# A change to a kernel

A Trainium2 kernel in Tile for eight cores. Each change is traced through the code before it is run; then its result is given, and at the end why.

## The inputs

From the reference program:

~~~python
kernel_name = 'mk_adaln_ffn_d2_seqx_r8_e472f6'
~~~

The reference program's inputs, by name, type and shape, before any split over the cores:

~~~text
x: bfloat16 [32, 128, 128]
cond_1024: bfloat16 [32, 128]
L0_cond_gate_w: bfloat16 [384, 4]
L0_cond_gate_b: bfloat16 [4]
L0_cond_time_w: bfloat16 [128, 8]
L0_cond_time_b: bfloat16 [8]
L0_cond_ew1: bfloat16 [4, 128, 512]
L0_cond_eb1: bfloat16 [4, 512]
L0_cond_ew2: bfloat16 [4, 512, 128]
L0_cond_eb2: bfloat16 [4, 128]
L0_cond_sw1: bfloat16 [128, 512]
L0_cond_sb1: bfloat16 [512]
L0_cond_sw2: bfloat16 [512, 128]
L0_cond_sb2: bfloat16 [128]
L0_ffn_w_router: bfloat16 [128, 8]
L0_ffn_w_gating: bfloat16 [128, 8]
L0_ffn_w_gate: bfloat16 [8, 128, 512]
L0_ffn_w_up: bfloat16 [8, 128, 512]
L0_ffn_w_down: bfloat16 [8, 512, 128]
L1_cond_W_router: bfloat16 [8, 256]
L1_cond_router_bias: bfloat16 [8]
L1_cond_s_w1: bfloat16 [2, 256, 128]
L1_cond_s_w3: bfloat16 [2, 256, 128]
L1_cond_s_w2: bfloat16 [2, 128, 256]
L1_cond_r_w1: bfloat16 [8, 128, 128]
L1_cond_r_w2: bfloat16 [8, 128, 128]
L1_ffn_U1: bfloat16 [128, 32]
L1_ffn_V1: bfloat16 [32, 512]
L1_ffn_b1: bfloat16 [512]
L1_ffn_U2: bfloat16 [512, 32]
L1_ffn_V2: bfloat16 [32, 128]
L1_ffn_b2: bfloat16 [128]
~~~

## The kernel

This version passes the check below.

~~~python
import numpy as np
import ml_dtypes
import concourse.bass as bass
from concourse import mybir
BF = mybir.dt.bfloat16
F32 = mybir.dt.float32
ACT = mybir.ActivationFunctionType
OP = mybir.AluOpType
AX = mybir.AxisListType
ET = mybir.EngineType
SHARD = ("core_a", "core_b", "hbm")
NB, L, D, F, E0, E1 = 4, 128, 128, 512, 4, 8
HD, WR = 42, 84
GROUPS = [(0, 2), (2, 2)]
def input_shard_spec():
    return {"x": (SHARD, None, None), "cond_1024": (SHARD, None)}
def kernel(tc, ins, outs):
    nc = tc.nc
    ins = {k: v[tuple(slice(None) for _ in v.shape)] for k, v in ins.items()}
    out = outs[0][:, :, :]
    V, S, PE, GP, SY = nc.vector, nc.scalar, nc.tensor, nc.gpsimd, nc.sync
    cst = np.zeros((128, 128 + 3), np.float32)
    cst[:, :128] = np.eye(128)
    cst[:HD, 128] = 1.0
    cst[HD:WR, 129] = 1.0
    cst[WR:, 130] = 1.0
    cst_d = nc.inline_tensor(cst.astype(ml_dtypes.bfloat16), name="ident_seg")
    with (
        tc.sbuf_pool(name="wp", bufs=1) as wp,
        tc.sbuf_pool(name="sp", bufs=2) as sp,
        tc.psum_pool(name="pm", bufs=5) as pm,
        tc.psum_pool(name="pa", bufs=2) as pa,
        tc.psum_pool(name="ps", bufs=1) as psm,
        tc.manual_schedule(engines={ET.PE, ET.Activation, ET.DVE, ET.SP, ET.Pool}),
        nc.allow_low_precision(reason="bf16 matmul operands"),
        nc.allow_non_contiguous_dma(reason="small rows"),
    ):
        def mm_tile(shape, dt=F32):
            return pm.tile(shape, dt, name="mm", tag="mm")
        def sm_tile(shape, dt=F32):
            return psm.tile(shape, dt, name="sm", tag="sm")
        def wt(shape, dt, name):
            return wp.tile(shape, dt, name=name)
        xt = wt([128, NB, D], BF, "xt")
        SY.dma_start(out=xt[:], in_=ins["x"].rearrange("b l d -> l b d"))
        cs = wt([128, 131], BF, "cs")
        S.dma_start(out=cs[:], in_=cst_d[:])
        ident, seg = cs[:, 0:128], cs[:, 128:131]
        bTb = wt([128, 6, 4], BF, "bTb")
        rows = wt([25, 128], BF, "rows")
        S.dma_start(out=bTb[:, 4, :], in_=ins["L0_cond_sb1"].rearrange("(p c) -> p c", c=4))
        S.dma_start(out=rows[0:4, :], in_=ins["cond_1024"])
        S.dma_start(out=rows[9:25, :], in_=ins["L1_cond_W_router"].rearrange("e (h d) -> (e h) d", h=2))
        S.dma_start(out=bTb[:, 0:4, :], in_=ins["L0_cond_eb1"].rearrange("e (p c) -> p e c", c=4))
        S.dma_start(out=rows[4:8, :], in_=ins["L0_cond_eb2"])
        S.dma_start(out=rows[8:9, :], in_=ins["L0_cond_sb2"].unsqueeze(0))
        w1a = wt([128, 5, F], BF, "w1a")
        w2a = wt([128, 5, 4, D], BF, "w2a")
        w1 = {e: w1a[:, e, :] for e in range(5)}
        w2 = {e: w2a[:, e] for e in range(5)}
        def load_w1(e, n=1):
            if e == 4:
                SY.dma_start(out=w1a[:, 4, :], in_=ins["L0_cond_sw1"])
            else:
                SY.dma_start(out=w1a[:, e:e + n, :], in_=ins["L0_cond_ew1"][e:e + n].rearrange("e d f -> d e f"))
        def load_w2(e, n=1):
            if e == 4:
                SY.dma_start(out=w2a[:, 4], in_=ins["L0_cond_sw2"].rearrange("(p c) d -> p c d", c=4))
            else:
                SY.dma_start(out=w2a[:, e:e + n], in_=ins["L0_cond_ew2"][e:e + n].rearrange("e (p c) d -> p e c d", c=4))
        gw = wt([128, 3, 4], BF, "gw")
        GP.dma_start(out=gw[:], in_=ins["L0_cond_gate_w"].rearrange("(s d) e -> d s e", s=3))
        tw = wt([128, 8], BF, "tw")
        GP.dma_start(out=tw[:], in_=ins["L0_cond_time_w"])
        gtb = wt([128, 20], BF, "gtb")
        GP.dma_start(out=gtb[:, 0:4], in_=ins["L0_cond_gate_b"].partition_broadcast(128))
        GP.dma_start(out=gtb[:, 4:12], in_=ins["L0_cond_time_b"].partition_broadcast(128))
        wrg = wt([128, 2, 8], BF, "wrg")
        GP.dma_start(out=wrg[:, 0, :], in_=ins["L0_ffn_w_router"])
        GP.dma_start(out=wrg[:, 1, :], in_=ins["L0_ffn_w_gating"])
        GP.dma_start(out=gtb[:, 12:20], in_=ins["L1_cond_router_bias"].partition_broadcast(128))
        GP.dma_start(out=bTb[:, 5, :], in_=ins["L1_ffn_b1"].rearrange("(p c) -> p c", c=4))
        u1 = wt([128, 32], BF, "u1")
        GP.dma_start(out=u1[:], in_=ins["L1_ffn_U1"])
        u2 = wt([128, 4, 32], BF, "u2")
        GP.dma_start(out=u2[:], in_=ins["L1_ffn_U2"].rearrange("(p c) r -> p c r", c=4))
        v2 = wt([32, 128], BF, "v2")
        GP.dma_start(out=v2[:], in_=ins["L1_ffn_V2"])
        v1 = wt([128, F], BF, "v1")
        for j in range(4):
            GP.dma_start(out=v1[32 * j:32 * j + 32, :], in_=ins["L1_ffn_V1"])
        b2b = wt([128, 128], BF, "b2b")
        GP.dma_start(out=b2b[:], in_=ins["L1_ffn_b2"].partition_broadcast(128))
        load_w1(4)
        load_w1(0)
        load_w1(3)
        load_w1(1, 2)
        load_w2(4)
        load_w2(0)
        load_w2(3)
        load_w2(1, 2)
        wga = wt([128, E1, F], BF, "wga")
        wua = wt([128, E1, F], BF, "wua")
        wda = wt([128, E1, 4, D], BF, "wda")
        wg = [wga[:, e, :] for e in range(E1)]
        wu = [wua[:, e, :] for e in range(E1)]
        wd = [wda[:, e] for e in range(E1)]
        def load_g(e):
            SY.dma_start(out=wga[:, e:e + 2, :], in_=ins["L0_ffn_w_gate"][e:e + 2].rearrange("e d f -> d e f"))
        def load_u(e):
            SY.dma_start(out=wua[:, e:e + 2, :], in_=ins["L0_ffn_w_up"][e:e + 2].rearrange("e d f -> d e f"))
        def load_d(e):
            SY.dma_start(out=wda[:, e:e + 2], in_=ins["L0_ffn_w_down"][e:e + 2].rearrange("e (p c) d -> p e c d", c=4))
        rw1 = wt([128, 8, D], BF, "rw1")
        sw13 = wt([128, 2, 4, D], BF, "sw13")
        rw2 = wt([128, 8, 128], BF, "rw2")
        sw2 = wt([128, 2, 256], BF, "sw2")
        load_g(0)
        load_u(0)
        SY.dma_start(out=rw1[:], in_=ins["L1_cond_r_w1"].rearrange("e f d -> (e f) d").rearrange("(p j) d -> p j d", j=8))
        SY.dma_start(out=sw13[:, 0], in_=ins["L1_cond_s_w1"].rearrange("e f d -> (e f) d").rearrange("(p j) d -> p j d", j=4))
        SY.dma_start(out=sw13[:, 1], in_=ins["L1_cond_s_w3"].rearrange("e f d -> (e f) d").rearrange("(p j) d -> p j d", j=4))
        load_d(0)
        load_g(2)
        load_u(2)
        load_d(2)
        SY.dma_start(out=rw2[:], in_=ins["L1_cond_r_w2"].rearrange("e d f -> d e f"))
        SY.dma_start(out=sw2[:], in_=ins["L1_cond_s_w2"].rearrange("e d f -> d e f"))
        for e in (4, 6):
            load_g(e)
            load_u(e)
            load_d(e)
        def ch(w, c):
            return w.rearrange("d (p c) -> d c p", c=4)[:, c, :]
        ones = wt([128, 128], F32, "ones")
        V.memset(ones[:], 1.0)
        warm = wt([128, 1], F32, "warm")
        S.activation(out=warm[:], in_=ones[:, 0:1], func=ACT.Gelu_apprx_tanh)
        xps = mm_tile([128, NB, 128], BF)
        for b in range(NB):
            PE.transpose(xps[:, b, :], xt[:, b, :], ident)
        xT = wt([128, NB, L], BF, "xT")
        V.tensor_copy(out=xT[:, 0:2, :], in_=xps[:, 0:2, :])
        S.activation(out=xT[:, 2:4, :], in_=xps[:, 2:4, :], func=ACT.Copy)
        agg = sm_tile([128, 3, NB])
        for b in range(NB):
            PE.matmul(agg[:, :, b], lhsT=xt[:, b, :], rhs=seg, start=True, stop=True, skip_group_check=True)
        bT = wt([128, 6, 4], F32, "bT")
        V.tensor_copy(out=bT[:, 4, :], in_=bTb[:, 4, :])
        aggs = wt([128, 3, NB], F32, "aggs")
        V.tensor_copy(out=aggs[:], in_=agg[:])
        acc_c = pa.tile([128, NB, L], F32, name="acc", tag="acc")
        hA = {e: wt([128, 4, NB, L], BF, f"hA{e}") for e in range(5)}
        def a_up(e, c):
            lo = HD if e == 2 else 0
            p = mm_tile([128, NB, L - lo])
            PE.matmul(p[:], lhsT=ch(w1[e], c), rhs=xT[:, :, lo:L], start=True, stop=True)
            S.activation(out=hA[e][:, c, :, lo:L], in_=p[:], func=ACT.Gelu_apprx_tanh, bias=bT[:, e, c:c + 1])
        def a_scale(e):
            lo = HD if e == 2 else 0
            for b in range(NB):
                V.tensor_scalar(out=hA[e][:, :, b, lo:L], in0=hA[e][:, :, b, lo:L], scalar1=wbe[:, b, e:e + 1], scalar2=None, op0=OP.mult)
        def a_down(e, c):
            for lo, hi in {1: [(0, HD), (WR, L)], 2: [(HD, L)]}.get(e, [(0, L)]):
                PE.matmul(acc_c[:, :, lo:hi], lhsT=w2[e][:, c, :], rhs=hA[e][:, c, :, lo:hi], start=e == 4 and c == 0,
                          stop=e == 2 and c == 3, skip_group_check=True)
        for c in range(4):
            a_up(4, c)
        rps = sm_tile([128, 25], BF)
        PE.transpose(rps[:, 0:25], rows[:], ident[0:25, 0:25])
        rT = wt([128, 25], F32, "rT")
        V.tensor_copy(out=rT[:], in_=rps[:, 0:25])
        condT, eb2T, sb2T = rT[:, 0:4], rT[:, 4:8], rT[:, 8:9]
        wrx = rT[:, 9:25].rearrange("p (e h) -> p h e", h=2)
        V.tensor_copy(out=bT[:, 0:4, :], in_=bTb[:, 0:4, :])
        th = wt([128, 4], F32, "th")
        S.activation(out=th[:], in_=condT, func=ACT.Tanh, scale=0.5)
        gws = wt([128, 3, 4], F32, "gws")
        V.tensor_scalar(out=gws[:, 0:2, :], in0=gw[:, 1:3, :], scalar1=1.0 / 86, scalar2=None, op0=OP.mult)
        V.tensor_tensor(out=gws[:, 2, :], in0=gws[:, 0, :], in1=gws[:, 1, :], op=OP.add)
        V.scalar_tensor_tensor(out=gws[:], in0=gw[:, 0, :].unsqueeze(1).to_broadcast([128, 3, 4]), scalar=1.0 / 128, in1=gws[:], op0=OP.mult, op1=OP.add)
        prod = wt([128, 64 + 48], F32, "prod")
        V.tensor_tensor(
            out=prod[:, 64:112].rearrange("p (s b e) -> p s b e", s=3, b=4),
            in0=aggs.unsqueeze(3).to_broadcast([128, 3, 4, 4]), in1=gws.unsqueeze(2).to_broadcast([128, 3, 4, 4]), op=OP.mult)
        bpr = wt([128, 48], F32, "bpr")
        V.tensor_scalar(out=bpr[:, 0:32].rearrange("p (b k) -> p b k", k=8), in0=gtb[:, 4:12].unsqueeze(1).to_broadcast([128, 4, 8]),
                        scalar1=1.0 / 128, scalar2=None, op0=OP.mult)
        V.tensor_scalar(out=bpr[:, 32:48].rearrange("p (b k) -> p b k", k=4), in0=gtb[:, 0:4].unsqueeze(1).to_broadcast([128, 4, 4]),
                        scalar1=1.0 / 128, scalar2=None, op0=OP.mult)
        sc = wt([128, 4], F32, "sc")
        V.scalar_tensor_tensor(out=sc[:], in0=th[:], scalar=1.0, in1=condT, op0=OP.add, op1=OP.mult)
        V.scalar_tensor_tensor(
            out=prod[:, 0:32].rearrange("p (b k) -> p b k", k=8),
            in0=sc.unsqueeze(2).to_broadcast([128, 4, 8]), scalar=0.5, in1=tw.unsqueeze(1).to_broadcast([128, 4, 8]), op0=OP.mult, op1=OP.mult)
        a_up(0, 0)
        lps = sm_tile([128, 48])
        PE.matmul(lps[:, 32:48], lhsT=ones[:], rhs=bpr[:, 32:48], start=True, stop=False, skip_group_check=True)
        for s in range(3):
            PE.matmul(lps[:, 32:48], lhsT=ones[:], rhs=prod[:, 64 + 16 * s:80 + 16 * s], start=False, stop=s == 2, skip_group_check=True)
        PE.matmul(lps[:, 0:32], lhsT=ones[:], rhs=bpr[:, 0:32], start=True, stop=False, skip_group_check=True)
        PE.matmul(lps[:, 0:32], lhsT=ones[:], rhs=prod[:, 0:32], start=False, stop=True, skip_group_check=True)
        lg = wt([128, 48], F32, "lg")
        V.tensor_copy(out=lg[:], in_=lps[:])
        md = lg[:, 0:32].rearrange("p (b k) -> p b k", k=8)
        g4 = wt([128, 4, 4], F32, "g4")
        V.scalar_tensor_tensor(out=g4[:], in0=md[:, :, 0:4], scalar=1.0, in1=lg[:, 32:48].rearrange("p (b e) -> p b e", e=4), op0=OP.add, op1=OP.mult)
        V.tensor_tensor(out=g4[:], in0=g4[:], in1=md[:, :, 4:8], op=OP.add)
        for c in range(1, 4):
            a_up(0, c)
        def exp_parts(shape, tag, power):
            t = sp.tile(shape, F32, name=tag + "t", tag=tag + "t")
            r = sp.tile(shape, F32, name=tag + "r", tag=tag + "r")
            def on_act(src):
                S.activation(out=t[:], in_=src, func=ACT.Tanh, scale=0.5 / power)
            def on_dve(dst):
                V.tensor_scalar(out=r[:], in0=t[:], scalar1=-1.0, scalar2=1.0, op0=OP.mult, op1=OP.add)
                V.reciprocal(out=r[:], in_=r[:])
                V.scalar_tensor_tensor(out=r[:], in0=t[:], scalar=1.0, in1=r[:], op0=OP.add, op1=OP.mult)
                k = power
                while k > 1:
                    V.tensor_tensor(out=dst if k == 2 else r[:], in0=r[:], in1=r[:], op=OP.mult)
                    k //= 2
            return on_act, on_dve
        S4 = [128, 4, 4]
        m1 = wt([128, 4], F32, "m1")
        V.tensor_reduce(out=m1[:], in_=g4[:], axis=AX.X, op=OP.max)
        gd = wt(S4, F32, "gd")
        V.tensor_tensor(out=gd[:], in0=g4[:], in1=m1.unsqueeze(2).to_broadcast(S4), op=OP.subtract)
        a_up(3, 0)
        ex_act, ex_dve = exp_parts(S4, "ge", 2)
        ex_act(gd[:])
        a_up(3, 1)
        gq = wt(S4, F32, "gq")
        V.tensor_scalar(out=gq[:], in0=gd[:], scalar1=0.0, scalar2=-3.0e38, op0=OP.is_ge, op1=OP.mult)
        V.tensor_tensor(out=gq[:], in0=gq[:], in1=gd[:], op=OP.add)
        m2 = wt([128, 4], F32, "m2")
        V.tensor_reduce(out=m2[:], in_=gq[:], axis=AX.X, op=OP.max)
        sel = wt(S4, F32, "sel")
        V.tensor_tensor(out=sel[:], in0=gd[:], in1=m2.unsqueeze(2).to_broadcast(S4), op=OP.is_ge)
        ex = wt(S4, F32, "ex")
        ex_dve(ex[:])
        z = wt([128, 2, 4], F32, "z")
        V.tensor_tensor(out=sel[:], in0=sel[:], in1=ex[:], op=OP.mult)
        V.tensor_reduce(out=z[:, 0, :], in_=ex[:], axis=AX.X, op=OP.add)
        V.tensor_reduce(out=z[:, 1, :], in_=sel[:], axis=AX.X, op=OP.add)
        V.scalar_tensor_tensor(out=z[:, 0, :], in0=z[:, 0, :], scalar=1e-8, in1=z[:, 1, :], op0=OP.mult, op1=OP.add)
        V.reciprocal(out=z[:, 0, :], in_=z[:, 0, :])
        wbe = wt(S4, F32, "wbe")
        V.tensor_tensor(out=wbe[:], in0=sel[:], in1=z[:, 0, :].unsqueeze(2).to_broadcast(S4), op=OP.mult)
        a_up(3, 2)
        a_up(3, 3)
        a_scale(0)
        for c in range(4):
            a_up(1, c)
            a_down(4, c)
        a_scale(3)
        for c in range(4):
            a_up(2, c)
            a_down(0, c)
        pb = wt(S4, F32, "pb")
        V.tensor_tensor(out=pb[:], in0=wbe[:], in1=eb2T.unsqueeze(1).to_broadcast(S4), op=OP.mult)
        cb = wt([128, 4, 3], F32, "cb")
        V.tensor_reduce(out=cb[:, :, 2], in_=pb[:], axis=AX.X, op=OP.add)
        V.tensor_scalar(out=cb[:, :, 2], in0=cb[:, :, 2], scalar1=sb2T, scalar2=None, op0=OP.add)
        V.tensor_tensor(out=cb[:, :, 0], in0=cb[:, :, 2], in1=pb[:, :, 2], op=OP.subtract)
        V.tensor_tensor(out=cb[:, :, 1], in0=cb[:, :, 2], in1=pb[:, :, 1], op=OP.subtract)
        a_scale(1)
        wrgf = wt([128, 16], F32, "wrgf")
        V.tensor_copy(out=wrgf[:, 0:8], in_=wrg[:, 0, :])
        V.tensor_scalar(out=wrgf[:, 8:16], in0=wrg[:, 1, :], scalar1=10.0, scalar2=None, op0=OP.mult)
        wrxf = wt([128, 8], F32, "wrxf")
        V.tensor_copy(out=wrxf[:], in_=wrx[:, 0, :])
        V.tensor_copy(out=bT[:, 5, :], in_=bTb[:, 5, :])
        V.tensor_tensor(
            out=prod[:, 32:64].rearrange("p (b k) -> p b k", k=8),
            in0=condT.unsqueeze(2).to_broadcast([128, 4, 8]), in1=wrx[:, 1, :].unsqueeze(1).to_broadcast([128, 4, 8]), op=OP.mult)
        a_scale(2)
        for e in (3, 1, 2):
            for c in range(4):
                a_down(e, c)
        rw1T = wt([128, 8, 16, 8], BF, "rw1T")
        sw13T = wt([128, 2, 4, 32, 4], BF, "sw13T")
        ru = wt([128, 12, 32], BF, "ru")
        u2T = wt([32, 4, 128], BF, "u2T")
        uv = wt([128, 4, 128], BF, "uv")
        def prep_r(i):
            p = mm_tile([128, 4, 128], BF)
            for j in range(4):
                PE.transpose(p[:, j, :], rw1[:, 4 * i + j, :], ident)
            S.activation(out=rw1T.rearrange("d e p j -> d j (e p)")[:, 4 * i:4 * i + 4, :], in_=p[:], func=ACT.Copy)
        def prep_s(i):
            p = mm_tile([128, 4, 128], BF)
            for j in range(4):
                PE.transpose(p[:, j, :], sw13[:, i, j, :], ident)
            S.activation(out=sw13T[:, i].rearrange("d k p j -> d j (k p)"), in_=p[:], func=ACT.Copy)
        def prep_u():
            p = mm_tile([128, 12, 32])
            for e in range(8):
                PE.matmul(p[:, e, :], lhsT=rw2[:, e, :], rhs=u1[:], start=True, stop=True, skip_group_check=True)
            for e in range(4):
                PE.matmul(p[:, 8 + e, :], lhsT=sw2[:, e // 2, 128 * (e % 2):128 * (e % 2) + 128], rhs=u1[:], start=True, stop=True, skip_group_check=True)
            S.activation(out=ru[:, 0:8, :], in_=p[:, 0:8, :], func=ACT.Copy, scale=0.25)
            S.activation(out=ru[:, 8:12, :], in_=p[:, 8:12, :], func=ACT.Copy, scale=0.125)
        def prep_t():
            p = mm_tile([32, 4, 128], BF)
            for c in range(4):
                PE.transpose(p[:, c, :], u2[:, c, :], ident)
            S.activation(out=u2T[:], in_=p[:], func=ACT.Copy)
        def prep_v():
            p = mm_tile([128, 4, 128])
            for c in range(4):
                PE.matmul(p[:, c, :], lhsT=u2T[:, c, :], rhs=v2[:], start=True, stop=True, skip_group_check=True)
            S.activation(out=uv[:], in_=p[:], func=ACT.Copy)
        def rw1c(e):
            return rw1T[:, e].rearrange("d p j -> d (p j)")
        def sw13c(i, k):
            return sw13T[:, i, k].rearrange("d p j -> d (p j)")
        N = 256
        c32 = wt([128, NB, L], F32, "c32")
        cT = wt([128, NB, L], BF, "cT")
        for b0 in (0, 2):
            a = acc_c[:, b0:b0 + 2]
            V.tensor_tensor(
                out=c32[:, b0:b0 + 2, 0:126].rearrange("p b (s l) -> p b s l", s=3),
                in0=a[:, :, 0:126].rearrange("p b (s l) -> p b s l", s=3),
                in1=cb[:, b0:b0 + 2].unsqueeze(3).to_broadcast([128, 2, 3, 42]), op=OP.add)
            V.tensor_tensor(out=c32[:, b0:b0 + 2, 126:128], in0=a[:, :, 126:128], in1=cb[:, b0:b0 + 2, 2:3].to_broadcast([128, 2, 2]), op=OP.add)
            S.activation(out=cT[:, b0:b0 + 2], in_=c32[:, b0:b0 + 2], func=ACT.Copy)
        lp = sm_tile([128, NB * 2, 8])
        for b in range(NB):
            PE.matmul(lp[:, 2 * b:2 * b + 2, :], lhsT=c32[:, b, :], rhs=wrgf[:], start=True, stop=True, skip_group_check=True)
        cTg = [cT[:, 2 * g:2 * g + 2].rearrange("p b l -> p (b l)") for g in range(2)]
        sgs, hs, csc = {}, {}, {}
        def b_gate(i):
            g, e, c0 = i // 16, i % 16 // 2, i % 2 * 2
            p = mm_tile([128, 2, N])
            for j in range(2):
                PE.matmul(p[:, j, :], lhsT=ch(wg[e], c0 + j), rhs=cTg[g], start=True, stop=True, skip_group_check=True)
            sgs[i] = sp.tile([128, 2, N], BF, name="sg", tag="sg", bufs=LEAD + 3)
            S.activation(out=sgs[i][:], in_=p[:], func=ACT.Silu)
        def b_bcast(k, direct):
            g, e = k // 4, k % 4 * 2
            p = mm_tile([128, 2, 2, L])
            for j in range(2):
                for b in range(2):
                    PE.matmul(p[:, j, b, :], lhsT=cw[:, 2 * g + b, e + j:e + j + 1].to_broadcast([128, 128]), rhs=ident, start=True, stop=True, skip_group_check=True)
            t = csc[k] = sp.tile([128, 2, N], BF, name="csc", tag="csc", bufs=3)
            pv = p.rearrange("p e b l -> p e (b l)")
            cv = cTg[g].unsqueeze(1).to_broadcast([128, 2, N])
            if direct:
                V.tensor_tensor(out=t[:], in0=pv, in1=cv, op=OP.mult)
            else:
                s = sp.tile([128, 2, N], BF, name="cwb", tag="cwb")
                S.activation(out=s[:], in_=pv, func=ACT.Copy)
                GP.tensor_tensor(out=t[:], in0=s[:], in1=cv, op=OP.mult)
        def b_up(i):
            e, c0 = i % 16 // 2, i % 2 * 2
            p = mm_tile([128, 2, N])
            for j in range(2):
                PE.matmul(p[:, j, :], lhsT=ch(wu[e], c0 + j), rhs=csc[i // 4][:, e % 2, :], start=True, stop=True, skip_group_check=True)
            hs[i] = sp.tile([128, 2, N], BF, name="hB", tag="hB", bufs=4)
            V.tensor_tensor(out=hs[i][:], in0=p[:], in1=sgs[i][:], op=OP.mult)
        accs = {}
        def b_down(i):
            g, e, c0 = i // 16, i % 16 // 2, i % 2 * 2
            if i % 16 == 0:
                accs[g] = pa.tile([128, N], F32, name="acc", tag="acc")
            for j in range(2):
                PE.matmul(accs[g][:], lhsT=wd[e][:, c0 + j, :], rhs=hs[i][:, j, :], start=i % 16 == 0 and j == 0, stop=i % 16 == 15 and j == 1)
        LEAD = 8
        k = NB * 2
        m = wt([128, k], F32, "rm")
        V.tensor_reduce(out=m[:], in_=lp[:], axis=AX.X, op=OP.max)
        d = wt([128, k, 8], F32, "rd")
        V.tensor_tensor(out=d[:], in0=lp[:], in1=m.unsqueeze(2).to_broadcast([128, k, 8]), op=OP.subtract)
        b_gate(0)
        b_gate(1)
        rx_act, rx_dve = exp_parts([128, k, 8], "rx", 8)
        rx_act(d[:])
        e_ = wt([128, NB, 2, 8], F32, "re")
        rx_dve(e_.rearrange("p b h e -> p (b h) e"))
        p_ = wt([128, NB, 8], F32, "rp")
        V.tensor_tensor(out=p_[:], in0=e_[:, :, 0, :], in1=e_[:, :, 1, :], op=OP.mult)
        z2 = wt([128, NB, 2], F32, "rz")
        V.tensor_reduce(out=z2[:], in_=e_[:], axis=AX.X, op=OP.add)
        s_ = wt([128, NB], F32, "rs")
        V.tensor_reduce(out=s_[:], in_=p_[:], axis=AX.X, op=OP.add)
        q_ = wt([128, NB], F32, "rq")
        V.scalar_tensor_tensor(out=q_[:], in0=z2[:, :, 0], scalar=1e-9, in1=z2[:, :, 1], op0=OP.mult, op1=OP.mult)
        V.tensor_tensor(out=s_[:], in0=s_[:], in1=q_[:], op=OP.add)
        V.reciprocal(out=s_[:], in_=s_[:])
        cw = wt([128, NB, 8], BF, "cw")
        V.tensor_tensor(out=cw[:], in0=p_[:], in1=s_.unsqueeze(2).to_broadcast([128, NB, 8]), op=OP.mult)
        prep_r(0)
        b_gate(2)
        b_gate(3)
        prep_r(1)
        b_gate(4)
        b_gate(5)
        prep_s(0)
        b_gate(6)
        b_gate(7)
        b_bcast(0, True)
        b_bcast(1, True)
        x1, x1b, hr, gates, gdt, PT, hD = {}, {}, {}, {}, {}, {}, {}
        def c_x1(g):
            xv = xT[:, 2 * g:2 * g + 2, :].rearrange("p b l -> p (b l)")
            x1b[g] = wt([128, N], BF, f"x1b{g}")
            V.tensor_tensor(out=x1b[g][:], in0=accs[g][:], in1=xv, op=OP.add)
            x1[g] = wt([128, N], F32, f"x1{g}")
            V.tensor_tensor(out=x1[g][:], in0=accs[g][:], in1=xv, op=OP.add)
            hr[g] = wt([128, 12, N], BF, f"hr{g}")
        def c_route(g):
            shp = [128, 2, 8]
            f = lambda nm, sh=shp: wt(sh, F32, f"{nm}{g}")
            t, q, s, se, mx, mk = f("rt"), f("rqq"), f("rss"), f("rse"), f("rmx"), f("rmk")
            dn, hh, aa = f("rdn", [128, 2]), f("rhh", [128, 2]), f("raa", [128, 2])
            st = {}
            gates[g] = s
            def logits():
                lp = st["lp"] = sm_tile([128, 2, 8])
                for b in range(2):
                    PE.matmul(lp[:, b, :], lhsT=ones[:], rhs=prod[:, 32 + 8 * (2 * g + b):40 + 8 * (2 * g + b)], start=True, stop=False, skip_group_check=True)
                    PE.matmul(lp[:, b, :], lhsT=x1[g][:, b * L:(b + 1) * L], rhs=wrxf[:], start=False, stop=True, skip_group_check=True)
            yield logits
            yield lambda: S.activation(out=t[:], in_=st["lp"][:], func=ACT.Tanh, scale=0.25)
            yield lambda: V.tensor_tensor(out=q[:], in0=t[:], in1=t[:], op=OP.mult)
            yield lambda: V.tensor_scalar(out=q[:], in0=q[:], scalar1=2.0, scalar2=2.0, op0=OP.mult, op1=OP.add)
            yield lambda: V.reciprocal(out=q[:], in_=q[:])
            yield lambda: V.scalar_tensor_tensor(out=q[:], in0=t[:], scalar=1.0, in1=q[:], op0=OP.add, op1=OP.mult)
            yield lambda: V.scalar_tensor_tensor(out=s[:], in0=t[:], scalar=1.0, in1=q[:], op0=OP.add, op1=OP.mult)
            yield lambda: V.tensor_tensor(out=se[:], in0=s[:], in1=gtb[:, 12:20].unsqueeze(1).to_broadcast(shp), op=OP.add)
            for b in range(2):
                yield lambda b=b: V.max(out=mx[:, b, :], in_=se[:, b, :])
            for b in range(2):
                yield lambda b=b: V.scalar_tensor_tensor(out=mk[:, b, :], in0=se[:, b, :], scalar=mx[:, b, 1:2], in1=s[:, b, :], op0=OP.is_ge, op1=OP.mult,
                                                         accum_out=dn[:, b:b + 1])
            yield lambda: V.tensor_scalar(out=hh[:], in0=dn[:], scalar1=1e-9, scalar2=0.5, op0=OP.is_le, op1=OP.mult)
            yield lambda: V.tensor_scalar(out=aa[:], in0=dn[:], scalar1=1e-9, scalar2=None, op0=OP.add)
            yield lambda: V.reciprocal(out=aa[:], in_=aa[:])
            yield lambda: V.scalar_tensor_tensor(out=aa[:], in0=dn[:], scalar=1e-9, in1=aa[:], op0=OP.is_gt, op1=OP.mult)
            for b in range(2):
                yield lambda b=b: V.tensor_scalar(out=s[:, b, :], in0=s[:, b, :], scalar1=aa[:, b:b + 1], scalar2=hh[:, b:b + 1], op0=OP.mult, op1=OP.add)
            for b in range(2):
                yield lambda b=b: V.scalar_tensor_tensor(out=s[:, b, :], in0=se[:, b, :], scalar=mx[:, b, 1:2], in1=s[:, b, :], op0=OP.is_ge, op1=OP.mult)
        def c_shared(g, i, silu):
            a, b = mm_tile([128, 2, N]), mm_tile([128, 2, N])
            for m_, p in ((0, a), (1, b)):
                for j in range(2):
                    PE.matmul(p[:, j, :], lhsT=sw13c(m_, 2 * i + j), rhs=x1b[g][:], start=True, stop=True, skip_group_check=True)
            t = sp.tile([128, 2, N], BF, name="cth", tag="cth")
            o = hr[g][:, 8 + 2 * i:10 + 2 * i, :]
            if silu:
                S.activation(out=t[:], in_=a[:], func=ACT.Silu)
                V.tensor_tensor(out=o, in0=b[:], in1=t[:], op=OP.mult)
            else:
                S.activation(out=t[:], in_=a[:], func=ACT.Tanh, scale=0.5)
                u = sp.tile([128, 2, N], BF, name="cus", tag="cus")
                V.scalar_tensor_tensor(out=u[:], in0=t[:], scalar=1.0, in1=a[:], op0=OP.add, op1=OP.mult)
                V.scalar_tensor_tensor(out=o, in0=b[:], scalar=0.5, in1=u[:], op0=OP.mult, op1=OP.mult)
        def c_routed(g, i):
            p = mm_tile([128, 2, N])
            for j in range(2):
                PE.matmul(p[:, j, :], lhsT=rw1c(2 * i + j), rhs=x1b[g][:], start=True, stop=True, skip_group_check=True)
            S.activation(out=hr[g][:, 2 * i:2 * i + 2, :], in_=p[:], func=ACT.Gelu)
        def c_down(g, b):
            p = mm_tile([128, 12, 32])
            for k in (8, 9, 10, 11, 0, 1, 2, 3, 4, 5, 6, 7):
                PE.matmul(p[:, k, :], lhsT=hr[g][:, k, b * L:(b + 1) * L], rhs=ru[:, k, :], start=True, stop=True, skip_group_check=True)
            t = gdt[g, b] = sp.tile([128, 12, 32], BF, name="gdt", tag="gdt", bufs=4)
            S.activation(out=t[:, 8:12, :], in_=p[:, 8:12, :], func=ACT.Copy)
            V.tensor_tensor(out=t[:, 0:8, :], in0=p[:, 0:8, :], in1=gates[g][:, b, :].unsqueeze(2).to_broadcast([128, 8, 32]), op=OP.mult)
        def c_turn(g):
            p = mm_tile([128, N])
            for b in range(2):
                for k, q in enumerate((2, 0, 1)):
                    PE.matmul(p[:, b * L:(b + 1) * L], lhsT=gdt[g, b][:, 4 * q:4 * q + 4, :].rearrange("p e r -> p (e r)"), rhs=ident,
                              start=k == 0, stop=k == 2, skip_group_check=True)
            PT[g] = wt([128, N], BF, f"PT{g}")
            V.tensor_copy(out=PT[g][:], in_=p[:])
        def d_hidden(g, c):
            p = mm_tile([128, N])
            PE.matmul(p[:], lhsT=ch(v1, c), rhs=PT[g][:], start=True, stop=True)
            if c == 0:
                hD[g] = wt([128, 4, N], BF, f"hD{g}")
            S.activation(out=hD[g][:, c, :], in_=p[:], func=ACT.Gelu_apprx_tanh, bias=bT[:, 5, c:c + 1])
        o = {}
        def d_out(g):
            p = mm_tile([128, 2, 128])
            two = lambda a, j: a.rearrange("p (t j) -> p j t", j=2)[:, j, :]
            for j in range(2):
                PE.matmul(p[:, j, :], lhsT=two(x1b[g], j), rhs=ident, start=True, stop=False, skip_group_check=True)
                for c in range(4):
                    PE.matmul(p[:, j, :], lhsT=two(hD[g][:, c, :], j), rhs=uv[:, c, :], start=False, stop=c == 3, skip_group_check=True)
            o[g] = wt([128, 2, 128], BF, f"o{g}")
            V.tensor_tensor(out=o[g][:], in0=p[:], in1=b2b.unsqueeze(1).to_broadcast([128, 2, 128]), op=OP.add)
        side = {}
        def at(i, *fs):
            side.setdefault(i, []).extend(fs)
        at(2, lambda: prep_s(1))
        at(4, prep_u)
        at(6, prep_t)
        at(8, prep_v)
        for i in range(32):
            if i + LEAD < 32:
                b_gate(i + LEAD)
            if i % 4 == 1 and 2 <= i // 4 + 2 < 8:
                b_bcast(i // 4 + 2, False)
            b_up(i)
            if i >= 2:
                b_down(i - 2)
            if i == 18:
                c_x1(0)
                route0 = list(c_route(0))
                step = 0
            if i >= 19:
                n = 2 if i < 22 else 2
                for fn in route0[step:step + n]:
                    fn()
                step += n
            if i == 20:
                c_shared(0, 0, True)
            if i == 22:
                c_shared(0, 1, True)
            if i in (24, 25, 26, 27):
                c_routed(0, i - 24)
            for fn in side.get(i, []):
                fn()
        b_down(30)
        b_down(31)
        for fn in route0[step:]:
            fn()
        c_x1(1)
        c_down(0, 0)
        c_down(0, 1)
        c_shared(1, 0, False)
        c_shared(1, 1, False)
        route1 = list(c_route(1))
        for fn in route1:
            fn()
        c_turn(0)
        for i in range(4):
            c_routed(1, i)
        for c in range(4):
            d_hidden(0, c)
        for b in range(2):
            c_down(1, b)
        d_out(0)
        c_turn(1)
        for c in range(4):
            d_hidden(1, c)
        d_out(1)
        ev = [wt([128, 8, 2 * 128], BF, f"ev{g}") for g in range(2)]
        with tc.collective(replica_groups=[list(range(8))], shared_outs=[ev[0][:], ev[1][:]], sems=2) as cc:
            inc = [cc.remote_dma_broadcast_einops(ev[g][:], o[g].rearrange("p j d -> p (j d)"), remote_sem=cc.sems[g], repeat="R p f -> S p R f") for g in range(2)]
            for g in range(2):
                cc.wait_inc(cc.sems[g], inc[g], acquire=[ev[g][:]])
        ov = out.rearrange("(r b) l d -> r (b l) d", b=NB)
        for g in range(2):
            SY.dma_start(out=ov[:, 256 * g:256 * g + 256, :].rearrange("r (p j) d -> p r (j d)", j=2), in_=ev[g][:])
~~~

## The check

Each version is built for the chip and then run in the instruction-level simulator with its race detector on. The run must end, and the outputs must be finite and agree with the reference within bounds. A version can fail by a data race, a semaphore race, a deadlock, NaN or inf, wrong values, a read of memory that it has not written, or a refusal by the build. The simulator fills memory that was never written with NaN and refuses most reads of bytes that still belong to an earlier tile. Tile gives a tile its slot at its first write; tiles of one tag take their slots in the order in which the code first writes them, while other ready work may be reordered; a deadlock over slots is found when the kernel is built.

## Change 1, to the kernel above

~~~diff
--- before.py
+++ after.py
@@ -46,14 +46,15 @@
         cs = wt([128, 131], BF, "cs")
         S.dma_start(out=cs[:], in_=cst_d[:])
         ident, seg = cs[:, 0:128], cs[:, 128:131]
-        bTb = wt([128, 6, 4], BF, "bTb")
-        rows = wt([25, 128], BF, "rows")
-        S.dma_start(out=bTb[:, 4, :], in_=ins["L0_cond_sb1"].rearrange("(p c) -> p c", c=4))
-        S.dma_start(out=rows[0:4, :], in_=ins["cond_1024"])
-        S.dma_start(out=rows[9:25, :], in_=ins["L1_cond_W_router"].rearrange("e (h d) -> (e h) d", h=2))
-        S.dma_start(out=bTb[:, 0:4, :], in_=ins["L0_cond_eb1"].rearrange("e (p c) -> p e c", c=4))
-        S.dma_start(out=rows[4:8, :], in_=ins["L0_cond_eb2"])
-        S.dma_start(out=rows[8:9, :], in_=ins["L0_cond_sb2"].unsqueeze(0))
+        ones = wt([128, 128], F32, "ones")
+        V.memset(ones[:], 1.0)
+        warm = wt([128, 1], F32, "warm")
+        S.activation(out=warm[:], in_=ones[:, 0:1], func=ACT.Gelu_apprx_tanh)
+        bTb = wt([128, 5, 4], BF, "bTb")
+        bT = wt([128, 5, 4], F32, "bT")
+        colb = wt([128, 9], BF, "colb")
+        condT = colb[:, 0:4]
+        rows = wt([16, 128], BF, "rows")
         w1a = wt([128, 5, F], BF, "w1a")
         w2a = wt([128, 5, 4, D], BF, "w2a")
         w1 = {e: w1a[:, e, :] for e in range(5)}
@@ -68,6 +69,16 @@
                 SY.dma_start(out=w2a[:, 4], in_=ins["L0_cond_sw2"].rearrange("(p c) d -> p c d", c=4))
             else:
                 SY.dma_start(out=w2a[:, e:e + n], in_=ins["L0_cond_ew2"][e:e + n].rearrange("e (p c) d -> p e c d", c=4))
+        load_w1(0)
+        SY.dma_start(out=bTb[:, 0:4, :], in_=ins["L0_cond_eb1"].rearrange("e (p c) -> p e c", c=4))
+        SY.dma_start(out=colb[:, 0:4], in_=ins["cond_1024"].rearrange("b d -> d b"))
+        load_w1(3)
+        load_w1(1, 2)
+        load_w1(4)
+        load_w2(0)
+        load_w2(3)
+        load_w2(1, 2)
+        load_w2(4)
         gw = wt([128, 3, 4], BF, "gw")
         GP.dma_start(out=gw[:], in_=ins["L0_cond_gate_w"].rearrange("(s d) e -> d s e", s=3))
         tw = wt([128, 8], BF, "tw")
@@ -75,11 +86,14 @@
         gtb = wt([128, 20], BF, "gtb")
         GP.dma_start(out=gtb[:, 0:4], in_=ins["L0_cond_gate_b"].partition_broadcast(128))
         GP.dma_start(out=gtb[:, 4:12], in_=ins["L0_cond_time_b"].partition_broadcast(128))
+        GP.dma_start(out=bTb[:, 4, :], in_=ins["L0_cond_sb1"].rearrange("(p c) -> p c", c=4))
+        GP.dma_start(out=colb[:, 4:8], in_=ins["L0_cond_eb2"].rearrange("b d -> d b"))
+        GP.dma_start(out=colb[:, 8:9], in_=ins["L0_cond_sb2"].unsqueeze(1))
         wrg = wt([128, 2, 8], BF, "wrg")
         GP.dma_start(out=wrg[:, 0, :], in_=ins["L0_ffn_w_router"])
         GP.dma_start(out=wrg[:, 1, :], in_=ins["L0_ffn_w_gating"])
+        GP.dma_start(out=rows[:], in_=ins["L1_cond_W_router"].rearrange("e (h d) -> (e h) d", h=2))
         GP.dma_start(out=gtb[:, 12:20], in_=ins["L1_cond_router_bias"].partition_broadcast(128))
-        GP.dma_start(out=bTb[:, 5, :], in_=ins["L1_ffn_b1"].rearrange("(p c) -> p c", c=4))
         u1 = wt([128, 32], BF, "u1")
         GP.dma_start(out=u1[:], in_=ins["L1_ffn_U1"])
         u2 = wt([128, 4, 32], BF, "u2")
@@ -91,14 +105,13 @@
             GP.dma_start(out=v1[32 * j:32 * j + 32, :], in_=ins["L1_ffn_V1"])
         b2b = wt([128, 128], BF, "b2b")
         GP.dma_start(out=b2b[:], in_=ins["L1_ffn_b2"].partition_broadcast(128))
-        load_w1(4)
-        load_w1(0)
-        load_w1(3)
-        load_w1(1, 2)
-        load_w2(4)
-        load_w2(0)
-        load_w2(3)
-        load_w2(1, 2)
+        bz = wt([128, 2, 128], BF, "bz")
+        V.memset(bz[:], 0.0)
+        pick = wt([128, 2, 256], BF, "pick")
+        V.memset(pick[:], 0.0)
+        for j in range(2):
+            V.memset(pick[32 * j:32 * j + 1, j, :], 1.0)
+            GP.dma_start(out=bz[32 * j:32 * j + 1], in_=ins["L1_ffn_b1"].rearrange("(p k j) -> j k p", k=2, j=2)[j:j + 1])
         wga = wt([128, E1, F], BF, "wga")
         wua = wt([128, E1, F], BF, "wua")
         wda = wt([128, E1, 4, D], BF, "wda")
@@ -132,10 +145,6 @@
             load_d(e)
         def ch(w, c):
             return w.rearrange("d (p c) -> d c p", c=4)[:, c, :]
-        ones = wt([128, 128], F32, "ones")
-        V.memset(ones[:], 1.0)
-        warm = wt([128, 1], F32, "warm")
-        S.activation(out=warm[:], in_=ones[:, 0:1], func=ACT.Gelu_apprx_tanh)
         xps = mm_tile([128, NB, 128], BF)
         for b in range(NB):
             PE.transpose(xps[:, b, :], xt[:, b, :], ident)
@@ -145,8 +154,7 @@
         agg = sm_tile([128, 3, NB])
         for b in range(NB):
             PE.matmul(agg[:, :, b], lhsT=xt[:, b, :], rhs=seg, start=True, stop=True, skip_group_check=True)
-        bT = wt([128, 6, 4], F32, "bT")
-        V.tensor_copy(out=bT[:, 4, :], in_=bTb[:, 4, :])
+        V.tensor_copy(out=bT[:, 0:4, :], in_=bTb[:, 0:4, :])
         aggs = wt([128, 3, NB], F32, "aggs")
         V.tensor_copy(out=aggs[:], in_=agg[:])
         acc_c = pa.tile([128, NB, L], F32, name="acc", tag="acc")
@@ -162,19 +170,14 @@
                 V.tensor_scalar(out=hA[e][:, :, b, lo:L], in0=hA[e][:, :, b, lo:L], scalar1=wbe[:, b, e:e + 1], scalar2=None, op0=OP.mult)
         def a_down(e, c):
             for lo, hi in {1: [(0, HD), (WR, L)], 2: [(HD, L)]}.get(e, [(0, L)]):
-                PE.matmul(acc_c[:, :, lo:hi], lhsT=w2[e][:, c, :], rhs=hA[e][:, c, :, lo:hi], start=e == 4 and c == 0,
-                          stop=e == 2 and c == 3, skip_group_check=True)
-        for c in range(4):
-            a_up(4, c)
-        rps = sm_tile([128, 25], BF)
-        PE.transpose(rps[:, 0:25], rows[:], ident[0:25, 0:25])
-        rT = wt([128, 25], F32, "rT")
-        V.tensor_copy(out=rT[:], in_=rps[:, 0:25])
-        condT, eb2T, sb2T = rT[:, 0:4], rT[:, 4:8], rT[:, 8:9]
-        wrx = rT[:, 9:25].rearrange("p (e h) -> p h e", h=2)
-        V.tensor_copy(out=bT[:, 0:4, :], in_=bTb[:, 0:4, :])
+                PE.matmul(acc_c[:, :, lo:hi], lhsT=w2[e][:, c, :], rhs=hA[e][:, c, :, lo:hi], start=e == 0 and c == 0,
+                          stop=e == 4 and c == 3, skip_group_check=True)
+        for c in range(2):
+            a_up(0, c)
         th = wt([128, 4], F32, "th")
         S.activation(out=th[:], in_=condT, func=ACT.Tanh, scale=0.5)
+        for c in range(2, 4):
+            a_up(0, c)
         gws = wt([128, 3, 4], F32, "gws")
         V.tensor_scalar(out=gws[:, 0:2, :], in0=gw[:, 1:3, :], scalar1=1.0 / 86, scalar2=None, op0=OP.mult)
         V.tensor_tensor(out=gws[:, 2, :], in0=gws[:, 0, :], in1=gws[:, 1, :], op=OP.add)
@@ -193,7 +196,8 @@
         V.scalar_tensor_tensor(
             out=prod[:, 0:32].rearrange("p (b k) -> p b k", k=8),
             in0=sc.unsqueeze(2).to_broadcast([128, 4, 8]), scalar=0.5, in1=tw.unsqueeze(1).to_broadcast([128, 4, 8]), op0=OP.mult, op1=OP.mult)
-        a_up(0, 0)
+        for c in range(2):
+            a_up(3, c)
         lps = sm_tile([128, 48])
         PE.matmul(lps[:, 32:48], lhsT=ones[:], rhs=bpr[:, 32:48], start=True, stop=False, skip_group_check=True)
         for s in range(3):
@@ -206,8 +210,7 @@
         g4 = wt([128, 4, 4], F32, "g4")
         V.scalar_tensor_tensor(out=g4[:], in0=md[:, :, 0:4], scalar=1.0, in1=lg[:, 32:48].rearrange("p (b e) -> p b e", e=4), op0=OP.add, op1=OP.mult)
         V.tensor_tensor(out=g4[:], in0=g4[:], in1=md[:, :, 4:8], op=OP.add)
-        for c in range(1, 4):
-            a_up(0, c)
+        a_up(3, 2)
         def exp_parts(shape, tag, power):
             t = sp.tile(shape, F32, name=tag + "t", tag=tag + "t")
             r = sp.tile(shape, F32, name=tag + "r", tag=tag + "r")
@@ -227,10 +230,10 @@
         V.tensor_reduce(out=m1[:], in_=g4[:], axis=AX.X, op=OP.max)
         gd = wt(S4, F32, "gd")
         V.tensor_tensor(out=gd[:], in0=g4[:], in1=m1.unsqueeze(2).to_broadcast(S4), op=OP.subtract)
-        a_up(3, 0)
+        a_up(3, 3)
         ex_act, ex_dve = exp_parts(S4, "ge", 2)
         ex_act(gd[:])
-        a_up(3, 1)
+        a_up(1, 0)
         gq = wt(S4, F32, "gq")
         V.tensor_scalar(out=gq[:], in0=gd[:], scalar1=0.0, scalar2=-3.0e38, op0=OP.is_ge, op1=OP.mult)
         V.tensor_tensor(out=gq[:], in0=gq[:], in1=gd[:], op=OP.add)
@@ -248,35 +251,42 @@
         V.reciprocal(out=z[:, 0, :], in_=z[:, 0, :])
         wbe = wt(S4, F32, "wbe")
         V.tensor_tensor(out=wbe[:], in0=sel[:], in1=z[:, 0, :].unsqueeze(2).to_broadcast(S4), op=OP.mult)
-        a_up(3, 2)
-        a_up(3, 3)
         a_scale(0)
-        for c in range(4):
+        for c in range(1, 4):
             a_up(1, c)
-            a_down(4, c)
         a_scale(3)
+        rps = sm_tile([128, 16], BF)
+        PE.transpose(rps[:], rows[:], ident[0:16, 0:16])
+        rT = wt([128, 16], F32, "rT")
+        V.tensor_copy(out=rT[:], in_=rps[:])
+        wrx = rT.rearrange("p (e h) -> p h e", h=2)
+        V.tensor_copy(out=bT[:, 4, :], in_=bTb[:, 4, :])
         for c in range(4):
             a_up(2, c)
             a_down(0, c)
+        a_scale(1)
+        eb2T, sb2T = colb[:, 4:8], colb[:, 8:9]
         pb = wt(S4, F32, "pb")
         V.tensor_tensor(out=pb[:], in0=wbe[:], in1=eb2T.unsqueeze(1).to_broadcast(S4), op=OP.mult)
+        wrgf = wt([128, 16], F32, "wrgf")
+        V.tensor_copy(out=wrgf[:, 0:8], in_=wrg[:, 0, :])
         cb = wt([128, 4, 3], F32, "cb")
         V.tensor_reduce(out=cb[:, :, 2], in_=pb[:], axis=AX.X, op=OP.add)
-        V.tensor_scalar(out=cb[:, :, 2], in0=cb[:, :, 2], scalar1=sb2T, scalar2=None, op0=OP.add)
+        V.tensor_scalar(out=wrgf[:, 8:16], in0=wrg[:, 1, :], scalar1=10.0, scalar2=None, op0=OP.mult)
+        V.tensor_tensor(out=cb[:, :, 2], in0=cb[:, :, 2], in1=sb2T.to_broadcast([128, 4]), op=OP.add)
+        wrxf = wt([128, 8], F32, "wrxf")
+        V.tensor_copy(out=wrxf[:], in_=wrx[:, 0, :])
         V.tensor_tensor(out=cb[:, :, 0], in0=cb[:, :, 2], in1=pb[:, :, 2], op=OP.subtract)
         V.tensor_tensor(out=cb[:, :, 1], in0=cb[:, :, 2], in1=pb[:, :, 1], op=OP.subtract)
-        a_scale(1)
-        wrgf = wt([128, 16], F32, "wrgf")
-        V.tensor_copy(out=wrgf[:, 0:8], in_=wrg[:, 0, :])
-        V.tensor_scalar(out=wrgf[:, 8:16], in0=wrg[:, 1, :], scalar1=10.0, scalar2=None, op0=OP.mult)
-        wrxf = wt([128, 8], F32, "wrxf")
-        V.tensor_copy(out=wrxf[:], in_=wrx[:, 0, :])
-        V.tensor_copy(out=bT[:, 5, :], in_=bTb[:, 5, :])
+        a_scale(2)
+        for c in range(4):
+            a_up(4, c)
+            a_down(3, c)
         V.tensor_tensor(
             out=prod[:, 32:64].rearrange("p (b k) -> p b k", k=8),
             in0=condT.unsqueeze(2).to_broadcast([128, 4, 8]), in1=wrx[:, 1, :].unsqueeze(1).to_broadcast([128, 4, 8]), op=OP.mult)
-        a_scale(2)
-        for e in (3, 1, 2):
+        S.activation(out=warm[:], in_=ones[:, 0:1], func=ACT.Silu)
+        for e in (1, 2, 4):
             for c in range(4):
                 a_down(e, c)
         rw1T = wt([128, 8, 16, 8], BF, "rw1T")
@@ -326,7 +336,7 @@
                 in0=a[:, :, 0:126].rearrange("p b (s l) -> p b s l", s=3),
                 in1=cb[:, b0:b0 + 2].unsqueeze(3).to_broadcast([128, 2, 3, 42]), op=OP.add)
             V.tensor_tensor(out=c32[:, b0:b0 + 2, 126:128], in0=a[:, :, 126:128], in1=cb[:, b0:b0 + 2, 2:3].to_broadcast([128, 2, 2]), op=OP.add)
-            S.activation(out=cT[:, b0:b0 + 2], in_=c32[:, b0:b0 + 2], func=ACT.Copy)
+            V.tensor_copy(out=cT[:, b0:b0 + 2], in_=c32[:, b0:b0 + 2])
         lp = sm_tile([128, NB * 2, 8])
         for b in range(NB):
             PE.matmul(lp[:, 2 * b:2 * b + 2, :], lhsT=c32[:, b, :], rhs=wrgf[:], start=True, stop=True, skip_group_check=True)
@@ -406,15 +416,15 @@
         x1, x1b, hr, gates, gdt, PT, hD = {}, {}, {}, {}, {}, {}, {}
         def c_x1(g):
             xv = xT[:, 2 * g:2 * g + 2, :].rearrange("p b l -> p (b l)")
-            x1b[g] = wt([128, N], BF, f"x1b{g}")
-            V.tensor_tensor(out=x1b[g][:], in0=accs[g][:], in1=xv, op=OP.add)
             x1[g] = wt([128, N], F32, f"x1{g}")
             V.tensor_tensor(out=x1[g][:], in0=accs[g][:], in1=xv, op=OP.add)
+            x1b[g] = wt([128, N], BF, f"x1b{g}")
+            S.activation(out=x1b[g][:], in_=x1[g][:], func=ACT.Copy)
             hr[g] = wt([128, 12, N], BF, f"hr{g}")
         def c_route(g):
             shp = [128, 2, 8]
             f = lambda nm, sh=shp: wt(sh, F32, f"{nm}{g}")
-            t, q, s, se, mx, mk = f("rt"), f("rqq"), f("rss"), f("rse"), f("rmx"), f("rmk")
+            t, u, q, s, se, mx, mk = f("rt"), f("ruu"), f("rqq"), f("rss"), f("rse"), f("rmx"), f("rmk")
             dn, hh, aa = f("rdn", [128, 2]), f("rhh", [128, 2]), f("raa", [128, 2])
             st = {}
             gates[g] = s
@@ -424,26 +434,27 @@
                     PE.matmul(lp[:, b, :], lhsT=ones[:], rhs=prod[:, 32 + 8 * (2 * g + b):40 + 8 * (2 * g + b)], start=True, stop=False, skip_group_check=True)
                     PE.matmul(lp[:, b, :], lhsT=x1[g][:, b * L:(b + 1) * L], rhs=wrxf[:], start=False, stop=True, skip_group_check=True)
             yield logits
-            yield lambda: S.activation(out=t[:], in_=st["lp"][:], func=ACT.Tanh, scale=0.25)
+            def tanh():
+                S.activation(out=t[:], in_=st["lp"][:], func=ACT.Tanh, scale=0.25)
+                S.activation(out=u[:], in_=t[:], func=ACT.Square, bias=1.0)
+            yield tanh
             yield lambda: V.tensor_tensor(out=q[:], in0=t[:], in1=t[:], op=OP.mult)
             yield lambda: V.tensor_scalar(out=q[:], in0=q[:], scalar1=2.0, scalar2=2.0, op0=OP.mult, op1=OP.add)
             yield lambda: V.reciprocal(out=q[:], in_=q[:])
-            yield lambda: V.scalar_tensor_tensor(out=q[:], in0=t[:], scalar=1.0, in1=q[:], op0=OP.add, op1=OP.mult)
-            yield lambda: V.scalar_tensor_tensor(out=s[:], in0=t[:], scalar=1.0, in1=q[:], op0=OP.add, op1=OP.mult)
+            yield lambda: V.tensor_tensor(out=s[:], in0=u[:], in1=q[:], op=OP.mult)
             yield lambda: V.tensor_tensor(out=se[:], in0=s[:], in1=gtb[:, 12:20].unsqueeze(1).to_broadcast(shp), op=OP.add)
             for b in range(2):
                 yield lambda b=b: V.max(out=mx[:, b, :], in_=se[:, b, :])
             for b in range(2):
                 yield lambda b=b: V.scalar_tensor_tensor(out=mk[:, b, :], in0=se[:, b, :], scalar=mx[:, b, 1:2], in1=s[:, b, :], op0=OP.is_ge, op1=OP.mult,
                                                          accum_out=dn[:, b:b + 1])
-            yield lambda: V.tensor_scalar(out=hh[:], in0=dn[:], scalar1=1e-9, scalar2=0.5, op0=OP.is_le, op1=OP.mult)
-            yield lambda: V.tensor_scalar(out=aa[:], in0=dn[:], scalar1=1e-9, scalar2=None, op0=OP.add)
+            yield lambda: V.tensor_scalar(out=hh[:], in0=dn[:], scalar1=1e-9, scalar2=1e30, op0=OP.is_le, op1=OP.mult)
+            yield lambda: V.tensor_tensor(out=q[:], in0=se[:], in1=mx[:, :, 1:2].to_broadcast(shp), op=OP.is_ge)
+            yield lambda: V.scalar_tensor_tensor(out=aa[:], in0=dn[:], scalar=1e-9, in1=hh[:], op0=OP.add, op1=OP.add)
+            yield lambda: V.scalar_tensor_tensor(out=q[:], in0=q[:], scalar=0.5e-30, in1=hh.unsqueeze(2).to_broadcast(shp), op0=OP.mult, op1=OP.mult)
             yield lambda: V.reciprocal(out=aa[:], in_=aa[:])
-            yield lambda: V.scalar_tensor_tensor(out=aa[:], in0=dn[:], scalar=1e-9, in1=aa[:], op0=OP.is_gt, op1=OP.mult)
             for b in range(2):
-                yield lambda b=b: V.tensor_scalar(out=s[:, b, :], in0=s[:, b, :], scalar1=aa[:, b:b + 1], scalar2=hh[:, b:b + 1], op0=OP.mult, op1=OP.add)
-            for b in range(2):
-                yield lambda b=b: V.scalar_tensor_tensor(out=s[:, b, :], in0=se[:, b, :], scalar=mx[:, b, 1:2], in1=s[:, b, :], op0=OP.is_ge, op1=OP.mult)
+                yield lambda b=b: V.scalar_tensor_tensor(out=s[:, b, :], in0=mk[:, b, :], scalar=aa[:, b:b + 1], in1=q[:, b, :], op0=OP.mult, op1=OP.add)
         def c_shared(g, i, silu):
             a, b = mm_tile([128, 2, N]), mm_tile([128, 2, N])
             for m_, p in ((0, a), (1, b)):
@@ -479,12 +490,18 @@
                               start=k == 0, stop=k == 2, skip_group_check=True)
             PT[g] = wt([128, N], BF, f"PT{g}")
             V.tensor_copy(out=PT[g][:], in_=p[:])
-        def d_hidden(g, c):
-            p = mm_tile([128, N])
-            PE.matmul(p[:], lhsT=ch(v1, c), rhs=PT[g][:], start=True, stop=True)
-            if c == 0:
+        zp = {}
+        def d_bias(g):
+            for k in range(2):
+                zp[g, k] = mm_tile([128, 2, N])
+                PE.matmul(zp[g, k][:], lhsT=bz[:, k, :], rhs=pick[:], start=True, stop=False, skip_group_check=True)
+        def d_hidden(g, k):
+            p = zp[g, k]
+            for j in range(2):
+                PE.matmul(p[:, j, :], lhsT=ch(v1, 2 * k + j), rhs=PT[g][:], start=False, stop=j == 1, skip_group_check=True)
+            if k == 0:
                 hD[g] = wt([128, 4, N], BF, f"hD{g}")
-            S.activation(out=hD[g][:, c, :], in_=p[:], func=ACT.Gelu_apprx_tanh, bias=bT[:, 5, c:c + 1])
+            S.activation(out=hD[g][:, 2 * k:2 * k + 2, :], in_=p[:], func=ACT.Gelu_apprx_tanh)
         o = {}
         def d_out(g):
             p = mm_tile([128, 2, 128])
@@ -502,54 +519,49 @@
         at(4, prep_u)
         at(6, prep_t)
         at(8, prep_v)
+        at(18, lambda: c_x1(0))
+        at(20, lambda: c_shared(0, 0, True))
+        at(21, lambda: c_shared(0, 1, True))
+        for i in range(4):
+            at(24 + i, lambda i=i: c_routed(0, i))
+        route0 = list(c_route(0))
+        for i in range(9):
+            at(20 + i, *route0[2 * i:2 * i + 2])
+        at(29, lambda: c_down(0, 0), lambda: c_down(0, 1), lambda: d_bias(0))
+        at(30, lambda: c_turn(0))
+        at(31, lambda: d_hidden(0, 0))
         for i in range(32):
             if i + LEAD < 32:
                 b_gate(i + LEAD)
-            if i % 4 == 1 and 2 <= i // 4 + 2 < 8:
+            if i % 4 == 1 and i // 4 + 2 < 8:
                 b_bcast(i // 4 + 2, False)
             b_up(i)
             if i >= 2:
                 b_down(i - 2)
-            if i == 18:
-                c_x1(0)
-                route0 = list(c_route(0))
-                step = 0
-            if i >= 19:
-                n = 2 if i < 22 else 2
-                for fn in route0[step:step + n]:
-                    fn()
-                step += n
-            if i == 20:
-                c_shared(0, 0, True)
-            if i == 22:
-                c_shared(0, 1, True)
-            if i in (24, 25, 26, 27):
-                c_routed(0, i - 24)
             for fn in side.get(i, []):
                 fn()
         b_down(30)
+        d_hidden(0, 1)
+        S.activation(out=warm[:], in_=ones[:, 0:1], func=ACT.Gelu)
         b_down(31)
-        for fn in route0[step:]:
+        c_x1(1)
+        route1 = list(c_route(1))
+        assert len(route0) == 18
+        for fn in route1[:2]:
             fn()
-        c_x1(1)
-        c_down(0, 0)
-        c_down(0, 1)
         c_shared(1, 0, False)
-        c_shared(1, 1, False)
-        route1 = list(c_route(1))
-        for fn in route1:
+        for fn in route1[2:]:
             fn()
-        c_turn(0)
+        d_out(0)
         for i in range(4):
             c_routed(1, i)
-        for c in range(4):
-            d_hidden(0, c)
+        S.activation(out=warm[:], in_=ones[:, 0:1], func=ACT.Gelu_apprx_tanh)
+        d_bias(1)
         for b in range(2):
             c_down(1, b)
-        d_out(0)
         c_turn(1)
-        for c in range(4):
-            d_hidden(1, c)
+        for k in range(2):
+            d_hidden(1, k)
         d_out(1)
         ev = [wt([128, 8, 2 * 128], BF, f"ev{g}") for g in range(2)]
         with tc.collective(replica_groups=[list(range(8))], shared_outs=[ev[0][:], ev[1][:]], sems=2) as cc:
~~~

### Trace

1. Hunks in order.
- `ones`, `warm` and the Gelu warm-up move up; `bTb` and `bT` shrink to [128,5,4]; `colb` [128,9] BF is new; `rows` shrinks to [16,128].
- The `load_w1`/`load_w2` order changes, with `bTb[:, 0:4]` and `colb[:, 0:4]` on the SP queue.
- `bTb[:, 4]`, `colb[:, 4:9]` and `rows` move to the Pool queue.
- `bz` and `pick` are new, replacing `bTb[:, 5]`.
- Expert order in phase A becomes 0, 3, 1, 2, 4, with new `start`/`stop` terms on `acc_c`.
- `rps` becomes [128,16] in tag `sm` and moves later; `eb2T`/`sb2T` come from `colb`.
- A Silu warm-up is added; `cT` moves from ACT to DVE.
- `c_x1` takes `x1b` from `x1` through ACT.
- `c_route` gets `u`, a Square, and new normalisation steps.
- `d_bias`/`zp` hold two `mm` banks; `d_hidden` handles two chunks per call.
- The phase B side work moves to `at(...)`; the tail calls are reordered and some are removed.

2. `colb` and `bTb` writers. Columns 0:4 come from `cond_1024` "b d -> d b", 4:8 from `L0_cond_eb2`, 8:9 from `L0_cond_sb2`. All three are issued before the first reader, `th`. Rows 0:4 of `bTb` are copied by `V.tensor_copy(out=bT[:, 0:4, :], ...)` before `a_up(0, 0)`, and row 4 before `a_up(4, 0)`. Is anything left reading index 5? The only such reader was `bias=bT[:, 5, c:c + 1]`, which the diff deletes. Names and bytes agree here.

3. Do the `acc_c` groups survive the new order? The first matmul is `a_down(0, 0)`, over columns 0:128 of all four batches, with `start=e == 0 and c == 0`: 512 fp32, the whole bank. Later ones accumulate: e=0 c=1..3, e=3 c=0..3, then 1, 2, 4. The last is e=4 c=3, with `stop`. `a_scale(0)`, `a_scale(3)`, `a_scale(1)` and `a_scale(2)` are each written before their `a_down`, and expert 4 needs no scale, as before. Expert 2 writes only from 42 on and is read only there. The sum is unchanged.

4. The `sm` tag has one slot. The write order is `agg`, `lps`, `rps`, `lp`, then the `lp` tiles of the routes. `lps` is read by the `lg` copy, written well before the `rps` transpose; `rps` is read by the `rT` copy before `lp`. No cycle appears. The transpose output has 16 bf16 columns, an even unit-step run, so the pairwise word write on the Trainium skill's PSUM page causes no shift.

5. Operands: `in1=sb2T.to_broadcast([128, 4])` is a [128,1] column stretched to four, SBUF and legal. `bz[32 * j:32 * j + 1]` and `pick[32 * j:32 * j + 1, j, :]` start at partitions 0 and 32. Both tiles are memset in full before the row writes, so no row is unwritten. Square with `bias=1.0` gives (t+1)², matching the two multiplies it replaces.

6. Bias by matmul. The source index is p·4 + k·2 + j, so bz[32j, k, p] = b1[4p + 2k + j], which is chunk c = 2k + j. `pick` has ones in row 32j for block j. Hence `zp[g, k][:, j, :]` receives the bias of chunk 2k + j, and `ch(v1, 2 * k + j)` adds the same chunk. `start=True` covers 2·256·4 = 2048 bytes, one bank; both `j` matmuls then find written bits set and add. Values hold.

7. `c_route` count: logits, tanh, three on `q`, `s`, `se` make 7; two max make 9; two `mk` make 11; `hh`, `q`, `aa`, `q`, reciprocal make 16; two final make 18. `assert len(route0) == 18` holds. For dn > 1e-9, hh = 0, so s = mk/(dn+1e-9). Otherwise hh = 1e30, aa is about 1e-30, and q = mask·0.5e-30·1e30 = 0.5. This agrees with the old form.

8. Do the held `zp` banks starve tag `mm` with 5 slots? At trip 29, `c_down(0,0)` and `c_down(0,1)` take two, `zp[0,0]` and `zp[0,1]` two more. At trip 30 `b_up(30)` takes the fifth; `c_turn(0)` takes the slot that `c_down(0,0)` frees after its ACT and DVE reads, which precede it on those queues. At 31 `b_up(31)` takes that of `c_down(0,1)`; `d_hidden(0, 0)` then frees `zp[0,0]`, and `d_hidden(0, 1)` the other. `c_shared(1, 0)` finds two. No cycle.

9. Side schedule for g = 0. At 18 `c_x1(0)` follows `b_down(16)`, while `accs[0]` finished with `b_down(15)` at trip 17. At 20 and 21 come `c_shared(0, 0, True)` and `c_shared(0, 1, True)`, at 24..27 `c_routed(0, 0..3)`, and route steps 0..17 at 20..28. `c_down(0, b)` at 29 reads all of `hr[0][:, 0:12]`: planes 0:8 from routed, 8:10 and 10:12 from the two shared calls. Complete.

10. The tail for g = 1. `c_x1(1)` makes a fresh `hr[1]`, [128,12,N], from `wp` with its own name. Its writers in the new text are `c_shared(1, 0, False)`, whose `o = hr[g][:, 8 + 2 * i:10 + 2 * i, :]` covers planes 8 and 9, and `c_routed(1, i)` for i = 0..3, covering 0..7. The diff removes `c_shared(1, 1, False)`. Is it put back through `at(...)` or further down? The added `at` lines name only group 0, and after `for fn in route1[2:]` come `d_out(0)`, `c_routed`, a warm-up, `d_bias(1)`, then `c_down(1, b)`. No line writes `hr[1][:, 10:12, :]`.

11. The reader: `c_down(1, 0)` runs `for k in (8, 9, 10, 11, 0, ...)` with `lhsT=hr[g][:, k, b * L:(b + 1) * L]`. At its third matmul, k = 10 reads 128 columns of never-written SBUF on 128 partitions. `ru[:, 10, :]` is valid, but the stationary operand is not. The product would go on through `gdt[1, b]`, `PT[1]`, `hD[1]` and `o[1]`. This holds on every schedule, as no writer exists to be ordered.

12. Weighing: the phase A reorder, the bias banks and the route algebra close. The missing second shared call for group 1 is certain and needs no particular timing. It is met first as a read of unwritten memory at the k = 10 matmul; NaN downstream would be the consequence, and is the nearest alternative name. The forecast is a failure by an unwritten read.

Verdict before the run: it reads memory that it has not written, or goes out of bounds (chance of passing: 3 in 100).

### Result

The version read memory that it had not written, or went out of bounds.

~~~text
concourse.bass_interp.WorkerFailure: Worker process crashed during simulation: 1 (exit code 1), 2 (exit code 1), 3 (exit code 1), 4 (exit code 1), 5 (exit code 1), 6 (exit code 1), 7 (exit code 1), 8 (exit code 1)
Worker 1 raised RuntimeError: Attempt to read data for sbuf tensor hr1_1067 (id: 179) accessed memory that's uninitialized
(The other workers' errors are in this exception's `raised`, and on stderr.)
~~~

## Trying a fix

Steps 10 and 11 found this fault: `hr1_1067` in worker 1's message is `hr[1]`, whose planes 10 and 11 lost their writer with the deleted `c_shared(1, 1, False)`. That call has to return before `c_down(1, 0)`; beside its sibling it follows `c_x1(1)` as well.

~~~diff
--- before.py
+++ after.py
@@ -551,4 +551,5 @@
             fn()
         c_shared(1, 0, False)
+        c_shared(1, 1, False)
         for fn in route1[2:]:
             fn()
~~~

With the call back, group 1 has writers for all twelve planes: 0 to 7 routed, 8 to 11 shared. The call takes two more of the five `mm` slots, but its readers and those of its sibling come before `d_out(0)` and `d_bias(1)` on their queues, and no `zp` bank of group 0 stays held, so no slot cycle forms. `cth` and `cus` have two slots each. The remaining risk is a wrong value behind the first fault. Chance of passing: 90 in 100.

The patched version passed the check.

The run confirms that with `c_shared(1, 1, False)` back every read finds written bytes and the outputs agree with the reference; the patched version was not run on a chip. The patch cures the fault by restoring a computation, and gives up no other part of the change. The call could also stand after the `route1[2:]` loop, before `c_down(1, 0)`; no run tested that place.

## Why change 1 failed

The deciding rule comes from the stated check: a version can fail by a read of memory that it has not written, and the matmul at k = 10 makes such a read. Before the change, the tail called `c_shared` with both indices for group 1, which protected the reader's planes.

A chip would be harmed: by the code, planes 10 and 11 go through `gdt[1, b]` and `PT[1]` into `o[1]`, so leftover SBUF bytes would enter the output (not run).

The trace in hindsight. The forecast was right, for the right cause. Step 10 decided it, by listing the writers of `hr[1]`; step 11 followed the gap to k = 10, the third matmul.

Step 2 is false where it says "The only such reader was `bias=bT[:, 5, c:c + 1]`". Index 5 had a second reader, `V.tensor_copy(out=bT[:, 5, :], in_=bTb[:, 5, :])`; the diff deletes that too, so the step's conclusion stands.

The first run settles that the unwritten read is met first. It stopped there, so by itself it does not confirm the values argued in steps 6 and 7; the patched version keeps those lines and passed the check.

To carry over. When a change rewrites a tail that calls one helper per group and index, list for each group's tile the planes every remaining call writes, and compare them with the planes its reader loops over.
